# A change to a kernel

A Trainium2 kernel in raw Bass. Each change is traced through the code before it is run; then its result is given, and at the end why.

## The inputs

From the reference program:

~~~python
kernel_name = 'mk_macaron_d1_jaxref_r8_2dbc9f'
~~~

The reference program's inputs, by name, type and shape:

~~~text
L0_attn_q: float32 [2, 512, 512]
L0_attn_w_qkv: float32 [6144, 512]
L0_attn_w_dense: float32 [512, 4096]
L0_ffn_gate_w: float32 [16, 512]
L0_ffn_w_gate_up: float32 [16, 256, 512]
L0_ffn_w_down: float32 [16, 512, 128]
L0_ffn_shared_w_gate_up: float32 [1024, 512]
L0_ffn_shared_w_down: float32 [512, 512]
~~~

## The kernel

This version passes the check below. Parts that the changes do not touch are left out, as marked.

~~~python
from contextlib import ExitStack
from collections import namedtuple
import concourse.bass as bass
from concourse import mybir
F32 = mybir.dt.float32
F32R = mybir.dt.float32r
U32 = mybir.dt.uint32
I32 = mybir.dt.int32
ALU = mybir.AluOpType
ACT = mybir.ActivationFunctionType
AX_X = mybir.AxisListType.X
P = 128
BATCH, SEQ, HID = 2, 512, 512
TOK = BATCH * SEQ
TT = TOK // P
HC = HID // P
NEXP, INTER = 16, 128
NSH = 4
HALF = TT // BATCH
SLOTS = NSH * BATCH
BEFORE = 4
TILES = (2 * TOK + NEXP * (P - 1)) // P
WORDS = TILES // 4 + 1
FIRST_BANKS = range(0, 2)
LAST_BANKS = range(2, 4)
EARLY_TILES = 9
LOADED_HALF = NEXP // 2 * 16
LOADED_ALL = NEXP * 16
ROUNDED = 12582912.0
DOWN_ORDER = (0, 1, 2, 3, 4, 6, 5, 7)
DOWN_AT = {s: DOWN_ORDER.index(s) for s in DOWN_ORDER}
RING = 4
GU = HC * 2 * INTER
FRONT = 2 * INTER
FW = GU + HID
WGU_AT = 20 * GU
HELD_BACK = WGU_AT // FW
KV, G, D = 8, 4, 128
ST = SEQ // P
SCORE_SCALE = float(D) ** -0.5
MASKED = -1.0e30
EPS = 1e-5
TRI = [P * i * (i + 1) // 2 for i in range(ST + 1)]
COL = [0, 512, 896, 1152]
PARTS = ((0, 0), (0, 1), (1, 0))
PRODUCTS = ("a11", "s2", "s3", "a22", "a12", "s1", "s4")
WEIGHT = {"a11": "b11", "s2": "t2", "s3": "t3", "a22": "t4", "a12": "b21", "s1": "t1", "s4": "b22"}
BLOCK = {"a11": (0, 0), "s2": (0, 1), "s3": (1, 1), "a22": (1, 0), "a12": (0, 0), "s1": (1, 1), "s4": (0, 1)}
FRESH = ("a11", "a12", "s1")
NP = len(PRODUCTS)
LEFT = ("a11", "a12", "a22", "s2", "s1", "s3", "s4")
RIGHT = ("b11", "t2", "t3", "t1", "t4", "b21", "b22")
SUMS = ("s3", "s1", "s2", "s4")
DONE = (-8, -7, -5, -3, -1, 0, 2, 4)
LAST = ("a11", "a12", "s2", "s1", "s3", "s4", "a22")
AHEAD_TILES = (2, 3)
LAST_BANK = {"a11": 3, "s2": 3, "s3": 3, "a22": 3, "a12": 2, "s1": 5, "s4": 5}
def build(nc, x_in, ffn_w, gate_w, wq, wkv, wd, out):
    keep = ExitStack()
    with keep:
        def sb(name, shape, dt, stack=keep):
            return stack.enter_context(nc.sbuf_tensor(name, shape, dt))
        def pair(name, shape, stack=keep):
            return [sb(f"{name}_hi", shape, F32R, stack), sb(f"{name}_lo", shape, F32R, stack)]
        def sem(name):
            return keep.enter_context(nc.semaphore(name))
        def sems(prefix, names):
            return namedtuple("Sems", names)(*[sem(f"{prefix}_{n}") for n in names.split()])
        bank = [keep.enter_context(nc.psum_tensor(f"bank{i}", [P, 512], F32)) for i in range(8)]
# ... lines 70 to 85 left out
        earlier = sb("earlier", [P, NEXP, NEXP], F32)
# ... lines 87 to 133 left out
        with ExitStack() as st:
# ... lines 135 to 152 left out
            def left_block(i, parities):
                block = pair(f"left0_{i}_{len(parities)}{parities[0]}", [P, 2 * P], st)
                for b in parities:
                    left0[b][i] = block
            for i in ("a22", "s3"):
                left_block(i, (0, 1))
            for i in ("a12", "s1", "s4"):
                left_block(i, (0,))
            for i in ("a11", "s2"):
                left_block(i, (0, 1))
            left_block("a12", (1,))
            vT = sb("vT", [P, SEQ], F32, st)
            vv = [pair(f"vv{b}", [P, ST - 1, D], st) for b in range(2)]
# ... lines 166 to 180 left out
        x_rows = nc.dram_tensor("x_rows", [TILES * P, HID], F32).ap()
        y_rows = nc.dram_tensor("y_rows", [TILES * P, HID], F32).ap()
        loaded = sems("loaded", "x0 x1 x2 x3 gate q kv d")
        consts = sems("consts", "mem ident below earlier counts fold ranks zero causal0 causal")
        NORMS = 3
# ... lines 186 to 199 left out
        att = sems("att", "w_hi w_lo proj_mm proj_hi proj_out s_mm masked exp inv normed t_mm t_hi t_lo "
                          "pv_mm o_mm added v_first left_hi left_lo left_sum right_hi right_lo right_sum")
        stored = sem("stored")
        def wait(eng, s, value):
            if isinstance(value, int) and value <= 0:
                return
            eng.wait_ge(s, value)
# ... lines 207 to 209 left out
        def ab_of(s):
            return ab[0 if s == SLOTS - 1 else s % 2]
        def gate_weights(e):
            return wgu_odd if e % 2 else wgu
        def down_weights(e):
            return wdn_late if e == NSH - 1 else wdn
        def norm_bank(n, t):
            if n == 1:
                return t
            return 1 if (n, t) == (2, 1) else 4 + t % 4
        def copies(n, k, count):
            return 16 * (n * len(range(k, TILES, RING)) + count)
        def places(eng, it, loads=False):
            word = eng.value_load(tile_w[0:1, bass.ds(it, 1)], min_val=0, max_val=NEXP ** (RING + 2) - 1)
            at = [(word >> 4 * k & NEXP - 1) * FW for k in range(RING + 2)]
            if not loads:
                return at, None
            late = [(word >> 4 * (k - 1) if k else word << 4) & LOADED_HALF for k in range(RING + 2)]
            return at, [e + LOADED_HALF for e in late]
        def tile_steps(step):
            for j in range(TILES + 1):
                step(j // RING, j % RING)
        def next_word(it, k):
            return k == RING - 1 and it < TILES // RING
        def exists(s, first, last):
            return first <= s <= last if isinstance(s, int) else True
        def att_slots(eng, slot):
            for k in range(8):
                slot(0, k)
            with eng.Fori(1, KV - 1) as g:
                for k in range(8):
                    slot(g, k)
            for k in range(8 + 1):
                slot(KV - 1, k)
        def att_tail(slot, first, last):
            for k in range(8 + first, 8 + last + 1):
                slot(KV - 1, k)
        UNITS = KV * BATCH * G
        def products(g, k):
            u = 8 * g + k
            if isinstance(u, int) and u > UNITS:
# ... lines 251 to 253 left out
                return []
            if not exists(u, 5, UNITS):
                return []
            first = 2 * ((k - 5) % 4)
# ... lines 258 to 260 left out
        def quad_of(g, k):
            return 2 * g + (k - 5) // 4
        def left(i, head_pair, b):
            return left1[i] if head_pair else left0[b][i]
        def last_read(i, g, k, head_pair):
            quad = 2 * g + (k - 1) // 4
            b = (k - 1) // 4 % 2
            back = 1 if head_pair or left0[0][i] is left0[1][i] else 2
            return NP * (quad - back) + PRODUCTS.index(i) + 1
        def evacuated(g, k):
            quad, r = 2 * g + k // 4, k % 4
            if r == 0:
                return att.left_lo, 2 * NP * (quad - 1) + NP + 1
            if r == 1:
                return att.left_sum, 2 * len(SUMS) * quad
            if r == 2:
                return att.left_lo, 2 * NP * quad + 1
            return att.left_sum, 2 * len(SUMS) * quad + len(SUMS)
        PROJ_AHEAD = 4
        QPOS = (0, 1, 3, 5)
        def qpos(u, r, among=QPOS):
            return r if isinstance(u, int) and u >= UNITS - G else among[r]
        XPOS = (None, 2, 4, 6)
        def first_cuts(cut, first=0, last=2 + G):
            flat = "p c d -> p (c d)"
            for n, (w, raw) in enumerate([(wks, raw_kv[:, 0]), (wvs, raw_kv[:, 1])]
                                         + [(wqs[r], raw_q[:, r]) for r in range(G)]):
                if first <= n < last:
                    cut(w[0][:].rearrange(flat), w[1][:].rearrange(flat), raw.rearrange(flat), n + 1)
        def cuts(g, k, cut):
            flat = "p c d -> p (c d)"
            base = 6 + 6 * g
            if exists(8 * g + k, 0, UNITS - 9):
                if k == 3:
                    cut(wks[0][:].rearrange(flat), wks[1][:].rearrange(flat), raw_kv[:, 0].rearrange(flat), base + 1)
                    cut(wvs[0][:].rearrange(flat), wvs[1][:].rearrange(flat), raw_kv[:, 1].rearrange(flat), base + 2)
                if 4 <= k <= 7:
                    r = k - 4
                    cut(wqs[r][0][:].rearrange(flat), wqs[r][1][:].rearrange(flat), raw_q[:, r].rearrange(flat),
                        base + 3 + r)
# ... lines 301 to 303 left out
            def load_x(pair_at):
                s = (loaded.x0, loaded.x1, loaded.x2, loaded.x3)[pair_at]
                part = slice(2 * pair_at, 2 * pair_at + 2)
                sp.dma_start(x[:, part, :], xv[:, part, :]).then_inc(s, 16)
            def load_shared(n, e):
                f = ffn[n]
                if e >= 2:
                    sp.wait_ge(f.dn_hi, e - 1)
                    sp.wait_ge(f.dn_lo, e - 1)
                sp.dma_start(raw_w[e % 2][:], ffn_w[NEXP + e]).then_inc(raw_loaded[e % 2], 16)
            def load_tile(n, it, k):
                j = 4 * it + k
                wait(sp, moe[n].x_mm, j - RING + 1)
                sp.dma_start(xn[:, k, :], x_rows[bass.ds(j * P, P), :]).then_inc(tile_in[k], 16)
            def store_tile(n, it, k):
                j = 4 * it + k
                sp.wait_ge(moe[n].y_out, j + 1)
                sp.dma_start(y_rows[bass.ds(j * P, P), :], xn[:, RING + k, :]).then_inc(tile_out[k], 16)
# ... lines 322 to 340 left out
                def load_expert(e):
                    if e == HELD_BACK:
                        sp.wait_ge(ffn[n].u_mm, 4)
                    sp.dma_start(experts[:, e * FW:(e + 1) * FW], ffn_w[e]).then_inc(moe[n].weights, 16)
                def first_half_there():
                    sp.wait_ge(moe[n].weights, LOADED_HALF)
                def some(*experts_at):
                    if n == 0:
                        for e in experts_at:
                            load_expert(e)
# ... lines 351 to 440 left out
            def low_gu(n, e):
                pool.wait_ge(ffn[n].gu_hi, e + 1)
                w = gate_weights(e)
                nc.gpsimd.tensor_tensor(w[1][:].rearrange("p c k i -> p (c k i)"), raw_w[e % 2][:, 0:GU],
                                        w[0][:].bitcast(F32).rearrange("p c k i -> p (c k i)"),
                                        ALU.subtract).then_inc(ffn[n].gu_lo, 1)
            def low_dn(n, e):
                pool.wait_ge(ffn[n].dn_hi, e + 1)
                nc.gpsimd.tensor_tensor(wdn[1][:], raw_w[e % 2][:, GU:FW], wdn[0][:].bitcast(F32),
                                        ALU.subtract).then_inc(ffn[n].dn_lo, 1)
            def routed(n):
                base = n * TILES
                def back(par, at, count):
                    pool.wait_ge(tile_part.back_hi, base + count)
                    nc.gpsimd.tensor_tensor(tback[par][1][:], experts[:, bass.ds(at + FRONT, GU - FRONT)],
                                            tback[par][0][:].bitcast(F32),
                                            ALU.subtract).then_inc(tile_part.back_lo, 1)
                def step(it, k):
                    nonlocal at
                    j, par = 4 * it + k, k % 2
                    if j <= TILES - 2:
                        back(1 - par, at[k + 2], j + 2)
                    if next_word(it, k):
                        at, _ = places(pool, it + 1)
# ... lines 465 to 507 left out
                def low(i):
                    n = RIGHT.index(i)
                    pool.wait_ge(att.right_hi, NP * g + n + 1)
                    if i in ("t1", "t2", "t3", "t4"):
                        pool.wait_ge(att.right_sum, 4 * g + ("t1", "t3", "t2", "t4").index(i) + 1)
                    nc.gpsimd.tensor_tensor(right[i][1][:], raw_b[i], right[i][0][:].bitcast(F32),
                                            ALU.subtract).then_inc(att.right_lo, 1)
                def combined(i, a, b):
                    nc.gpsimd.tensor_tensor(raw_b[i], raw_b[a], raw_b[b], ALU.subtract).then_inc(att.right_sum, 1)
# ... lines 517 to 533 left out
            def low_part(hi, lo, raw, count):
                wait(pool, att.w_hi, count)
                nc.gpsimd.tensor_tensor(lo, raw, hi.bitcast(F32), ALU.subtract).then_inc(att.w_lo, 1)
# ... lines 537 to 546 left out
        def _(act):
            def roots(n, h):
                act.wait_ge(norm[n].var, 2 * h + 1 if n == 2 else h + 1)
                part = slice(HALF * h, HALF * h + HALF)
                nc.scalar.activation(root[:, part], rvar[:, part], ACT.Sqrt).then_inc(norm[n].root, 1)
            def scaled(n, h):
                act.wait_ge(norm[n].var, 2 * h + 2)
                for t in range(HALF * h, HALF * h + HALF):
                    nc.scalar.activation(xn[:, t, :], x[:, t, :], ACT.Identity, bias=newt[:, t:t + 1],
                                         scale=rstd[:, t:t + 1]).then_inc(norm[n].mul, 1)
            def turned_norm(n, h):
                for t in range(HALF * h, HALF * h + HALF):
                    act.wait_ge(norm[n].transposed, t + 1)
                    nc.scalar.activation(xnT[0][:, :, t * P:(t + 1) * P],
                                         bank[norm_bank(n, t)][:].rearrange("p (c t) -> p c t", c=HC),
                                         ACT.Copy).then_inc(norm[n].hi, 1)
            def router(n):
                for b in range(BATCH):
                    act.wait_ge(route[n].logits, b + 1)
                    nc.scalar.activation(logT[b], bank[1 + 2 * b][0:2 * NEXP, :],
                                         ACT.Copy).then_inc(route[n].out, 1)
            def weigh(n):
                act.wait_ge(route[n].sub, 1)
                nc.scalar.activation(ratio[:], below_top[:], ACT.Exp).then_inc(route[n].exp, 1)
            def cut_gu(n, e):
                f = ffn[n]
                act.wait_ge(raw_loaded[e % 2], 16 * (n * NSH // 2 + e // 2 + 1))
                wait(act, f.u_mm, 2 * (e - 1))
                if e == NSH - 1:
                    act.wait_ge(moe[n].y_mm, TILES)
                nc.scalar.activation(gate_weights(e)[0][:].rearrange("p c k i -> p (c k i)"), raw_w[e % 2][:, 0:GU],
                                     ACT.Copy).then_inc(f.gu_hi, 1)
            def cut_dn(n, e):
                f = ffn[n]
                if e < NSH - 1:
                    wait(act, f.d_mm, 4 * 2 * e)
                nc.scalar.activation(down_weights(e)[0][:], raw_w[e % 2][:, GU:FW], ACT.Copy).then_inc(f.dn_hi, 1)
            def gate(n, s):
                f = ffn[n]
                act.wait_ge(f.g_mm, s + 1)
                wait(act, f.act_lo, s - 1)
                if s == 1:
                    act.wait_ge(route[n].turned, 1)
                nc.scalar.activation(sg[s % 2][:], bank[s % 2][:], ACT.Silu).then_inc(f.silu, 1)
            def high(n, s):
                f = ffn[n]
                act.wait_ge(f.mul, s + 1)
                wait(act, f.d_mm, 4 * (s - 1))
                nc.scalar.activation(ab_of(s)[0][:], sg[s % 2][:], ACT.Copy).then_inc(f.act_hi, 1)
            def shared(n, first, last):
                for s in range(first, last):
                    if s % 2 and s // 2 + 1 < NSH:
                        cut_gu(n, s // 2 + 1)
                    gate(n, s)
                    if s == SLOTS - 3:
                        cut_dn(n, NSH - 1)
                    high(n, s)
                    if s == 2:
                        cut_dn(n, 1)
# ... lines 606 to 608 left out
                def turned(par, count):
                    act.wait_ge(m.x_mm, count)
                    nc.scalar.activation(xT[par][0][:].rearrange("p c t -> p (c t)"), bank[2 + par][:],
                                         ACT.Copy).then_inc(m.x_out, 1)
                def front(at):
                    nc.scalar.activation(tfront[0][:], experts[:, bass.ds(at, FRONT)],
                                         ACT.Copy).then_inc(tile_part.front_hi, 1)
                def back(par, at, there):
                    act.wait_ge(m.weights, there)
                    nc.scalar.activation(tback[par][0][:], experts[:, bass.ds(at + FRONT, GU - FRONT)],
                                         ACT.Copy).then_inc(tile_part.back_hi, 1)
# ... lines 620 to 648 left out
            def high_part(hi, lo, raw, count):
                nc.scalar.activation(hi, raw, ACT.Copy).then_inc(att.w_hi, 1)
            def attention():
                def high_parts(g, k):
                    u = 8 * g + k
                    if k == 3 and exists(u, 0, UNITS - 9):
                        act.wait_ge(loaded.kv, 16 * (g + 2))
                        act.wait_ge(att.proj_mm, PROJ_AHEAD + 7 * (2 * g) + XPOS[2] + 1)
                    if 4 <= k <= 7 and exists(u, 0, UNITS - 9):
                        act.wait_ge(loaded.q, 16 * (g + 2))
                        act.wait_ge(att.proj_mm, PROJ_AHEAD + 7 * (2 * g + (k - 1) // 4) + QPOS[(k - 1) % 4] + 1)
                    for i in {2: ("b11",), 3: ("t2", "t3"), 4: ("t1",), 5: ("t4", "b21"), 6: ("b22",)}.get(k, ()):
                        right_hi(g, i)
                    cuts(g, k, high_part)
                def right_hi(g, i):
                    if i == "b11":
                        act.wait_ge(loaded.d, 16 * (g + 1))
                    if i in ("t1", "t2", "t3", "t4"):
                        act.wait_ge(att.right_sum, 4 * g + ("t1", "t3", "t2", "t4").index(i) + 1)
                    used = {w: n for n, w in enumerate(WEIGHT[p] for p in PRODUCTS)}[i]
                    wait(act, att.o_mm, NP * (2 * g - 1) + used + 1)
                    nc.scalar.activation(right[i][0][:], raw_b[i], ACT.Copy).then_inc(att.right_hi, 1)
                def left_hi(g, k, i, src):
                    head_pair, b = ((k - 1) // 2) % 2, (k - 1) // 4 % 2
                    quad = 2 * g + (k - 1) // 4
                    if i in SUMS:
                        act.wait_ge(att.left_sum, len(SUMS) * (2 * quad + head_pair) + SUMS.index(i) + 1)
                    wait(act, att.o_mm, last_read(i, g, k, head_pair))
                    nc.scalar.activation(left(i, head_pair, b)[0][:], src, ACT.Copy).then_inc(att.left_hi, 1)
                def heads(g, k):
                    u = 8 * g + k
                    act.wait_ge(att.pv_mm, u)
                    if k % 2:
                        wait(act, att.left_lo, NP * (4 * g + k // 2))
                        nc.scalar.activation(first_o[:], bank[1][:], ACT.Copy)
                        left_hi(g, k, "a11", bank[1][:, 0:2 * P])
                    else:
                        left_hi(g, k, "a12", bank[1][:, 0:2 * P])
                        left_hi(g, k, "a22", bank[1][:, 2 * P:])
                        left_hi(g, k, "s2", first_o[:, 0:2 * P])
                        left_hi(g, k, "s1", first_o[:, 2 * P:])
                        left_hi(g, k, "s3", o_diff[:])
                def turned_hi(u, n, lo_col, hi_col, b):
                    act.wait_ge(att.t_mm, 3 * u + n + 1)
                    if n == 0:
                        wait(act, att.pv_mm, u)
                    if n == 2:
                        nc.scalar.activation(pT_last[:], bank[b][:, hi_col - lo_col:hi_col - lo_col + P], ACT.Copy)
                    nc.scalar.activation(pT[0][:, lo_col:hi_col], bank[b][:, 0:hi_col - lo_col],
                                         ACT.Copy).then_inc(att.t_hi, 1)
                def query(src):
                    nc.scalar.activation(q_first[:], src[:, 0:P], ACT.Copy)
                    nc.scalar.activation(qT[0][:, P:], src[:, P:], ACT.Copy).then_inc(att.proj_hi, 1)
                def key(b):
                    nc.scalar.activation(k_first[b][:], bank[0][:, 0:P], ACT.Copy)
                    nc.scalar.activation(kT[b][0][:], bank[0][:], ACT.Copy).then_inc(att.proj_hi, 1)
                def value(b):
                    nc.scalar.activation(v_last[b][:], bank[0][:, 3 * P:], ACT.Copy)
                    nc.scalar.activation(vv[b][0][:, 0:3, :].rearrange("p c d -> p (c d)"), bank[0][:, 0:3 * P],
                                         ACT.Copy).then_inc(att.proj_hi, 1)
# ... lines 709 to 804 left out
        def _(dve):
# ... lines 806 to 810 left out
                def then(ins):
                    count[0] += 1
                    ins.then_inc(norm_chain, 1)
                    dve.wait_ge(norm_chain, count[0])
# ... lines 815 to 837 left out
            def statistics_ahead():
                dve.wait_ge(att.added, NP * (2 * KV - 1) - 1)
                for t in AHEAD_TILES:
                    nc.vector.bn_stats(stats[:, t, :], x[:, t, :]).then_inc(norm_chain, 1)
# ... lines 842 to 852 left out
                    return
                for t in range(HALF * h, HALF * h + HALF):
                    nc.vector.tensor_scalar(xn[:, t, :], x[:, t, :], mv[:, t, 0:1], rstd[:, t:t + 1], ALU.subtract,
                                            ALU.mult).then_inc(s.mul, 1)
            def normalise(n, h):
                scaled(n, h, statistics(n, h))
            def turned_norm(n, h, first=0, last=HALF):
                s = norm[n]
                for t in range(HALF * h + first, HALF * h + last):
                    dve.wait_ge(s.hi, t + 1)
                    nc.vector.tensor_tensor(xnT[1][:, :, t * P:(t + 1) * P],
                                            bank[norm_bank(n, t)][:].rearrange("p (c t) -> p c t", c=HC),
                                            xnT[0][:, :, t * P:(t + 1) * P].bitcast(F32),
                                            ALU.subtract).then_inc(s.lo, 1)
            def router(n):
                s = route[n]
                count = [0]
                def then(ins):
                    count[0] += 1
                    ins.then_inc(s.chain, 1)
                    dve.wait_ge(s.chain, count[0])
                logits = bank[7][:, 0:TT * NEXP].rearrange("p (t e) -> p t e", e=NEXP)
                dve.wait_ge(s.turned, 1)
                then(nc.vector.tensor_copy(scores[:], logits))
                for t in range(TT):
                    last = nc.vector.max(top8[:, t, :], scores[:, t, :])
                then(last)
                for t in range(TT):
                    last = nc.vector.max_index(idx8[:, t, :], top8[:, t, :], scores[:, t, :])
                then(last)
                then(nc.vector.tensor_copy(idxf[:], idx8[:]))
                dve.wait_ge(consts.counts, 1)
                for m in range(2):
                    then(nc.vector.tensor_tensor(hot[:, m], counts[:, 0:NEXP].unsqueeze(1).to_broadcast([P, TT, NEXP]),
                                                 idxf[:, :, m:m + 1].to_broadcast([P, TT, NEXP]), ALU.is_equal))
                nc.vector.tensor_tensor(chosen[:], hot[:, 0], hot[:, 1], ALU.add).then_inc(s.chosen, 1)
                nc.vector.tensor_tensor(below_top[:], top8[:, :, 1], top8[:, :, 0], ALU.subtract).then_inc(s.sub, 1)
                return then
            def place(n, then):
                s = route[n]
                rank = bank[2][:, 0:TT * NEXP].rearrange("p (t e) -> p t e", e=NEXP)
                total = bank[2][:, TT * NEXP:(TT + 1) * NEXP]
                dve.wait_ge(s.ranked, 1)
                then(nc.vector.tensor_scalar(ntile[:], total, 1.0 / P, (P - 1) / (2.0 * P), ALU.mult, ALU.add))
                then(nc.vector.tensor_scalar(ntile[:], ntile[:], ROUNDED, -ROUNDED, ALU.add, ALU.add))
                then(nc.vector.tensor_tensor(wide[:, 0:NEXP, :], earlier[:],
                                             ntile[:].unsqueeze(1).to_broadcast([P, NEXP, NEXP]), ALU.mult))
                then(nc.vector.tensor_reduce(ahead[:], wide[:, 0:NEXP, :], AX_X, ALU.add))
                nc.vector.tensor_tensor(upto[:], ahead[:], ntile[:], ALU.add)
                then(nc.vector.scalar_tensor_tensor(out=spot[:], in0=ahead[:].unsqueeze(1).to_broadcast([P, TT, NEXP]),
                                                    scalar=float(P), in1=rank, op0=ALU.mult, op1=ALU.add))
                then(nc.vector.tensor_tensor(hot[:], hot[:], spot[:].unsqueeze(1).to_broadcast([P, 2, TT, NEXP]),
                                             ALU.mult))
                then(nc.vector.tensor_reduce(rowf[:], hot[:], AX_X, ALU.add))
                nc.vector.tensor_copy(rows[:].rearrange("p t m -> p m t"), rowf[:]).then_inc(s.rows, 1)
            def tabulate(n, then):
                s = route[n]
                then(nc.vector.tensor_tensor(wide[0:1], counts[0:1].unsqueeze(2).to_broadcast([1, TILES + 3, NEXP]),
                                             upto[0:1].unsqueeze(1).to_broadcast([1, TILES + 3, NEXP]), ALU.is_gt))
                then(nc.vector.tensor_reduce(tilef[:], wide[0:1], AX_X, ALU.add))
                then(nc.vector.tensor_scalar(tilef[:], tilef[:], float(NEXP - 1), None, ALU.min))
                span = RING * (WORDS - 1) + 1
                then(nc.vector.tensor_copy(wordf[:], tilef[:, 0:span:RING]))
                for m in range(1, RING + 2):
                    then(nc.vector.scalar_tensor_tensor(out=wordf[:], in0=tilef[:, m:m + span:RING],
                                                        scalar=float(NEXP ** m), in1=wordf[:], op0=ALU.mult,
                                                        op1=ALU.add))
                then(nc.vector.tensor_copy(tile_w[:], wordf[:]))
                dve.wait_ge(s.exp, 1)
                then(nc.vector.tensor_scalar(tsum[:], ratio[:], 2.0, 2.0, ALU.mult, ALU.add))
                then(nc.vector.reciprocal(wtop[:, :, 0], tsum[:]))
                nc.vector.tensor_tensor(wtop[:, :, 1], wtop[:, :, 0], ratio[:], ALU.mult).then_inc(s.table, 1)
            def low_gu(n, e):
                dve.wait_ge(ffn[n].gu_hi, e + 1)
                w = gate_weights(e)
                nc.vector.tensor_tensor(w[1][:].rearrange("p c k i -> p (c k i)"), raw_w[e % 2][:, 0:GU],
                                        w[0][:].bitcast(F32).rearrange("p c k i -> p (c k i)"),
                                        ALU.subtract).then_inc(ffn[n].gu_lo, 1)
            def low_dn(n, e):
                dve.wait_ge(ffn[n].dn_hi, e + 1)
                w = down_weights(e)
                nc.vector.tensor_tensor(w[1][:], raw_w[e % 2][:, GU:FW], w[0][:].bitcast(F32),
                                        ALU.subtract).then_inc(ffn[n].dn_lo, 1)
            def add_down(n, s, tiles=range(HALF)):
                f = ffn[n]
                for t in tiles:
                    tile = HALF * (s % 2) + t
                    dve.wait_ge(f.d_mm, HALF * DOWN_AT[s] + t + 1)
                    if s < BEFORE:
                        wait(dve, f.added, HALF * (s - 2) + t + 1)
                    else:
                        dve.wait_ge(moe[n].added, 8 * (s % 2) + 4 * (t // 2) + 3 + t % 2)
                    nc.vector.scalar_tensor_tensor(out=x[:, tile, :], in0=bank[4 + t][:], scalar=0.5,
                                                   in1=x[:, tile, :], op0=ALU.mult, op1=ALU.add).then_inc(f.added, 1)
            def multiply(n, s):
                f = ffn[n]
                dve.wait_ge(f.silu, s + 1)
                dve.wait_ge(f.u_mm, s + 1)
                nc.vector.tensor_tensor(sg[s % 2][:], sg[s % 2][:], bank[2 + s % 2][:], ALU.mult).then_inc(f.mul, 1)
            def low(n, s):
                f = ffn[n]
                dve.wait_ge(f.act_hi, s + 1)
                nc.vector.tensor_tensor(ab_of(s)[1][:], sg[s % 2][:], ab_of(s)[0][:].bitcast(F32),
                                        ALU.subtract).then_inc(f.act_lo, 1)
            def shared(n, first, last):
                for s in range(first, last):
                    if s == 1:
                        low_gu(n, 1)
                    if s % 2 and s != 1 and s // 2 + 1 < NSH:
                        low_gu(n, s // 2 + 1)
                    multiply(n, s)
                    low(n, s)
                    if s:
                        add_down(n, s - 1)
                    if s == 2:
                        low_dn(n, 1)
            def routed(n):
                m = moe[n]
                base = n * TILES
                def turned(par, count):
                    dve.wait_ge(m.x_out, count)
                    nc.vector.tensor_tensor(xT[par][1][:].rearrange("p c t -> p (c t)"), bank[2 + par][:],
                                            xT[par][0][:].bitcast(F32).rearrange("p c t -> p (c t)"),
                                            ALU.subtract).then_inc(tile_part.x_lo, 1)
                def front(at, count):
                    dve.wait_ge(tile_part.front_hi, base + count)
                    nc.vector.tensor_tensor(tfront[1][:], experts[:, bass.ds(at, FRONT)],
                                            tfront[0][:].bitcast(F32), ALU.subtract).then_inc(tile_part.front_lo, 1)
                def step(it, k):
                    nonlocal at
                    j, par = 4 * it + k, k % 2
                    if exists(j, 0, TILES - 2):
                        turned(1 - par, j + 2)
                        front(at[k + 2], j + 2)
                    if exists(j, 0, TILES - 1):
                        dve.wait_ge(m.silu, j + 1)
                        nc.vector.tensor_tensor(ht[:], ht[:], bank[par][:, INTER:2 * INTER],
                                                ALU.mult).then_inc(m.mul, 1)
                    if j == 0:
                        add_down(n, BEFORE - 1, LAST_BANKS)
                    if exists(j, 1, TILES):
                        dve.wait_ge(m.y_mm, j)
                        if exists(j, RING + 1, TILES):
                            dve.wait_ge(tile_out[(k - 1) % 4], copies(n, (k - 1) % 4, it + (k - 1) // 4))
                        nc.vector.tensor_copy(xn[:, RING + (k - 1) % 4, :], bank[6 + 1 - par][:]).then_inc(m.y_out, 1)
                    if next_word(it, k):
                        at, _ = places(dve, it + 1)
                dve.wait_ge(route[n].table, 1)
                at, _ = places(dve, 0)
                front(at[1], 1)
                turned(0, 1)
                add_down(n, BEFORE - 1, FIRST_BANKS)
                dve.wait_ge(route[n].scattered, 2 * TT * 16)
                tile_steps(step)
            def combine(n, t):
                for m in range(2):
                    for tile in (t, t + 1):
                        if m == 0:
                            dve.wait_ge(gathered[tile], 2 * 16 * (n + 1))
                            dve.wait_ge(ffn[n].added, HALF * BEFORE)
                        wait(dve, moe[n].added, 2 * t + 2 * m - 1 + tile - t)
                        nc.vector.scalar_tensor_tensor(out=x[:, tile, :], in0=yg[:, tile, m, :],
                                                       scalar=wtop[:, tile, m:m + 1], in1=x[:, tile, :],
                                                       op0=ALU.mult, op1=ALU.add).then_inc(moe[n].added, 1)
            def attention():
                def turned_lo(u, n, lo_col, hi_col, b):
                    dve.wait_ge(att.t_hi, 3 * u + n + 1)
                    nc.vector.tensor_tensor(pT[1][:, lo_col:hi_col], bank[b][:, 0:hi_col - lo_col],
                                            pT[0][:, lo_col:hi_col].bitcast(F32), ALU.subtract).then_inc(att.t_lo, 1)
                def low(dst, src, hi, s):
                    nc.vector.tensor_tensor(dst, src, hi.bitcast(F32), ALU.subtract).then_inc(s, 1)
                def add_product(product, b):
                    i, before, o_bank = product
                    half, c = BLOCK[i]
                    part = x[:, 4 * b + 2 * half:4 * b + 2 * half + 2, c * (HID // 2):(c + 1) * (HID // 2)]
                    dve.wait_ge(att.o_mm, before + 1)
                    if isinstance(before, int) and before >= NP * (2 * KV - 1):
                        for p in [p for p in LAST[:LAST.index(i)] if BLOCK[p] == BLOCK[i]][-1:]:
                            dve.wait_ge(att.added, NP * (2 * KV - 1) + LAST.index(p) + 1)
                    nc.vector.tensor_tensor(part, o_bank[:].rearrange("p (t c) -> p t c", t=2), part,
                                            ALU.add).then_inc(att.added, 1)
                def left_lo(g, k, i, src):
                    head_pair, b = ((k - 1) // 2) % 2, (k - 1) // 4 % 2
                    quad = 2 * g + (k - 1) // 4
                    dve.wait_ge(att.left_hi, NP * (2 * quad + head_pair) + LEFT.index(i) + 1)
                    if i in SUMS:
                        dve.wait_ge(att.left_sum, len(SUMS) * (2 * quad + head_pair) + SUMS.index(i) + 1)
                    block = left(i, head_pair, b)
                    nc.vector.tensor_tensor(block[1][:], src, block[0][:].bitcast(F32),
                                            ALU.subtract).then_inc(att.left_lo, 1)
                def left_sum(dst, a, z, op):
                    nc.vector.tensor_tensor(dst, a, z, op).then_inc(att.left_sum, 1)
                def heads(g, k):
                    u = 8 * g + k
                    dve.wait_ge(att.pv_mm, u)
                    if k % 2:
                        left_lo(g, k, "a11", bank[1][:, 0:2 * P])
                        return
                    first, second = first_o[:, 0:2 * P], first_o[:, 2 * P:]
                    done = len(SUMS) * (4 * g + k // 2 - 1)
                    dve.wait_ge(att.left_hi, NP * (4 * g + k // 2 - 1) + 1)
                    left_sum(o_diff[:], first, second, ALU.subtract)
                    dve.wait_ge(att.left_hi, NP * (4 * g + k // 2 - 1) + LEFT.index("a22") + 1)
                    left_sum(second, bank[1][:, 2 * P:], second, ALU.add)
                    left_lo(g, k, "a12", bank[1][:, 0:2 * P])
                    dve.wait_ge(att.left_sum, done + 2)
                    left_sum(first, second, first, ALU.subtract)
                    left_lo(g, k, "a22", bank[1][:, 2 * P:])
                norm_then = None
                def slot(g, k):
                    nonlocal norm_then
                    u, par, r, b = 8 * g + k, k % 2, k % 4, (k // 4) % 2
                    quad = 2 * g + k // 4
                    if exists(u, 0, UNITS - 1):
                        for n, (i, bk, c) in enumerate(((3, 3, 0), (2, 4, 0), (0, 4, 384), (1, 5, 0))):
                            if n != 2:
                                dve.wait_ge(att.s_mm, 3 * u + (0, 1, 1, 2)[n] + 1)
                                nc.vector.memset(idle[:, n:n + 1], 0.0)
                            w = P * (i + 1)
                            nc.vector.tensor_tensor_reduce(sp_[par][:, TRI[i]:TRI[i + 1]], bank[bk][:, c:c + w],
                                                           causal[:, 512 - w:512], -SCORE_SCALE, 3.0e38, ALU.add,
                                                           ALU.min, nmax[par][:, i:i + 1]).then_inc(att.masked, 1)
                    late = r in (1, 3) and exists(u, 3, UNITS + 1)
                    todo = products(g, k)
                    if isinstance(u, int) and u == UNITS:
                        add_product(todo[-1], b=0)
                        todo = products(g, k + 1)
                    if exists(u, 1, UNITS):
                        turned_lo(u - 1, 0, COL[0], COL[1], 6)
                        turned_lo(u - 1, 1, COL[1], COL[2], 7)
                    if r and todo and exists(u, 0, UNITS):
                        add_product(todo.pop(0), b=(k - 5) // 4 % 2)
                    if late:
                        left_lo(g, k - 1, "s2", first_o[:, 0:2 * P])
                        left_sum(first_o[:, 0:2 * P], bank[1][:, 0:2 * P], first_o[:, 0:2 * P], ALU.subtract)
                    if isinstance(u, int) and u == UNITS:
                        add_product(todo[0], b=1)
                        todo = []
                    if isinstance(u, int) and u > UNITS:
                        adds = {product[0]: product for product in todo}
                        left_lo(g, k - 1, "s1", first_o[:, 2 * P:])
                        scaled(2, 0, norm_then)
                        add_product(adds["a12"], b=1)
                        add_product(adds["s2"], b=1)
                        left_lo(g, k - 1, "s3", o_diff[:])
                        add_product(adds["s1"], b=1)
                        left_lo(g, k - 1, "s4", first_o[:, 0:2 * P])
                        turned_norm(2, 0, 0, 2)
                        add_product(adds["s3"], b=1)
                        turned_norm(2, 0, 2, HALF)
                        add_product(adds["s4"], b=1)
                        norm_then = statistics(2, 1, lambda: add_product(adds["a22"], b=1))
                        return
                    if exists(u, 0, UNITS - 1):
                        dve.wait_ge(att.exp, 4 * u + 4)
                        nc.vector.reciprocal(pinv[par][:], psumr[par][:]).then_inc(att.inv, 1)
                    if exists(u, 1, UNITS):
                        turned_lo(u - 1, 2, COL[2], COL[3], 6)
                    if isinstance(u, int) and u == 0:
                        dve.wait_ge(att.proj_hi, 4)
                        low(qT[1][:, P:], bank[2][:, P:], qT[0][:, P:], att.proj_out)
                        dve.wait_ge(att.proj_hi, 5)
                        low(kT[1][1][:], bank[0][:], kT[1][0][:], att.proj_out)
                    elif exists(u, 0, UNITS - 2):
                        turns = 2 if isinstance(u, int) and u == 1 else qpos(u, r, (0, 1, 3, 4))
                        dve.wait_ge(att.proj_hi, 3 + 6 * quad + turns + 1)
                        low(qT[1][:, P:], bank[0][:, P:], qT[0][:, P:], att.proj_out)
                    if isinstance(u, int) and u == UNITS - 1:
                        add_product(todo.pop(0), b=0)
                    if late:
                        left_lo(g, k - 1, "s1", first_o[:, 2 * P:])
                        left_lo(g, k - 1, "s3", o_diff[:])
                        left_lo(g, k - 1, "s4", first_o[:, 0:2 * P])
                    for product in todo:
                        add_product(product, b=(k - 5) // 4 % 2)
                    if isinstance(u, int) and u == UNITS - 1:
                        statistics_ahead()
                    if isinstance(u, int) and u == UNITS:
                        norm_then = statistics(2, 0, lambda: heads(g, k))
                    elif exists(u, 1, UNITS):
                        heads(g, k)
                    if exists(u, 2, UNITS - 5):
                        if r == 1:
                            dve.wait_ge(att.proj_hi, 3 + 6 * quad + 2 + 1)
                            low(kT[1 - b][1][:], bank[0][:], kT[1 - b][0][:], att.proj_out)
                        if r == 2:
                            dve.wait_ge(att.proj_mm, PROJ_AHEAD + 7 * quad + XPOS[2] + 1)
                            nc.vector.tensor_copy(vT[:], bank[0][:]).then_inc(att.proj_out, 1)
                        if r == 3:
                            dve.wait_ge(att.proj_hi, 3 + 6 * quad + 5 + 1)
                            low(vv[1 - b][1][:, 0:3, :].rearrange("p c d -> p (c d)"), bank[0][:, 0:3 * P],
                                vv[1 - b][0][:, 0:3, :].rearrange("p c d -> p (c d)"), att.proj_out)
                dve.wait_ge(consts.causal, 1)
                dve.wait_ge(att.proj_hi, 1)
                low(kT[0][1][:], bank[0][:], kT[0][0][:], att.proj_out)
                then = statistics(1, 1)
                dve.wait_ge(att.proj_hi, 2)
                low(qT[1][:, P:], bank[1][:, P:], qT[0][:, P:], att.proj_out)
                scaled(1, 1, then)
                dve.wait_ge(att.proj_hi, 3)
                nc.vector.tensor_tensor(vv[0][1][:, 0:3, :].rearrange("p c d -> p (c d)"), bank[0][:, 0:3 * P],
                                        vv[0][0][:, 0:3, :].bitcast(F32).rearrange("p c d -> p (c d)"),
                                        ALU.subtract).then_inc(att.proj_out, 2)
                turned_norm(1, 1)
                att_slots(dve, slot)
                att_tail(slot, 1, 1)
                return norm_then
            def feed_forward(n, norm_then):
                if n == 0:
                    normalise(2 * n, 0)
                    turned_norm(2 * n, 0)
                    low_gu(n, 0)
                    normalise(2 * n, 1)
                else:
                    scaled(2 * n, 1, norm_then)
                if n == 0:
                    dve.wait_ge(once.gate_hi, 1)
                    nc.vector.tensor_tensor(gw[:, :, 1, :], gw_raw[:], gw[:, :, 0, :].bitcast(F32),
                                            ALU.subtract).then_inc(once.gate_lo, 1)
                turned_norm(2 * n, 1)
                low_dn(n, 0)
                shared(n, 0, 1)
                then = router(n)
                place(n, then)
                shared(n, 1, 2)
                tabulate(n, then)
                shared(n, 2, BEFORE)
                multiply(n, BEFORE)
                routed(n)
                low(n, BEFORE)
                low_gu(n, NSH - 1)
                multiply(n, BEFORE + 1)
                low(n, BEFORE + 1)
                dve.wait_ge(ffn[n].dn_lo, NSH - 1)
                low_dn(n, NSH - 1)
                combine(n, 0)
                multiply(n, SLOTS - 2)
                low(n, SLOTS - 2)
                combine(n, 2)
                add_down(n, SLOTS - 2)
            feed_forward(0, None)
            then = statistics(1, 0)
            multiply(0, SLOTS - 1)
            scaled(1, 0, then)
            low(0, SLOTS - 1)
            turned_norm(1, 0)
            combine(0, 4)
            combine(0, 6)
            add_down(0, SLOTS - 1)
            feed_forward(1, attention())
            multiply(1, SLOTS - 1)
            low(1, SLOTS - 1)
            combine(1, 4)
            combine(1, 6)
            add_down(1, SLOTS - 1)
        @block.tensor
        def _(pe):
            def turn_norm(n, h):
                if n == 0:
                    pe.wait_ge(consts.ident, 1)
                for t in range(HALF * h, HALF * h + HALF):
                    pe.wait_ge(norm[n].mul, t + 1)
                    if n != 1:
                        wait(pe, norm[n].lo, t - 3)
                    for c in range(HC):
                        last = nc.tensor.transpose(bank[norm_bank(n, t)][:, c * P:(c + 1) * P], xn[:, t, c * P:(c + 1) * P],
                                                   ident[:])
                    last.then_inc(norm[n].transposed, 1)
            def router(n):
                if n == 0:
                    pe.wait_ge(once.gate_lo, 1)
                    pe.wait_ge(consts.fold, 2)
                for b in range(BATCH):
                    pe.wait_ge(norm[2 * n].lo, HALF * (b + 1))
                    for c in range(HC):
                        nc.tensor.matmul(bank[1 + 2 * b][0:2 * NEXP, :], gw[:, c].rearrange("p a e -> p (a e)"),
                                         xnT[0][:, c, b * SEQ:(b + 1) * SEQ],
                                         start=(c == 0), stop=False, skip_group_check=True)
                        last = nc.tensor.matmul(bank[1 + 2 * b][0:NEXP, :], gw[:, c, 0, :],
                                                xnT[1][:, c, b * SEQ:(b + 1) * SEQ],
                                                start=False, stop=(c == HC - 1), skip_group_check=True)
                    last.then_inc(route[n].logits, 1)
                for t in range(TT):
                    if t % HALF == 0:
                        pe.wait_ge(route[n].out, t // HALF + 1)
                    last = nc.tensor.matmul(bank[7][:, t * NEXP:(t + 1) * NEXP],
                                            logT[t // HALF][:, t % HALF * P:(t % HALF + 1) * P], fold[:],
                                            start=True, stop=True)
                last.then_inc(route[n].turned, 1)
            def first_gate_up(n):
                f = ffn[n]
                for m, (a, b) in enumerate(PARTS):
                    if m == 0:
                        pe.wait_ge(f.gu_hi, 1)
                        pe.wait_ge(norm[2 * n].hi, HALF)
                    elif m == 1:
                        pe.wait_ge(norm[2 * n].lo, HALF)
                    else:
                        pe.wait_ge(f.gu_lo, 1)
                    for half, done in ((0, f.g_mm), (1, f.u_mm)):
                        if n == 1 and m == 0:
                            if half == 0:
                                pe.wait_ge(att.added, NP * (2 * KV - 1))
                            else:
                                pe.wait_ge(att.added, NP * (2 * KV - 1) + LAST.index("a12") + 1)
                        for c in range(HC):
                            last = nc.tensor.matmul(bank[2 * half][:], gate_weights(0)[a][:, c, half, :], xnT[b][:, c, 0:SEQ],
# ... lines 1260 to 1280 left out
            def down(n, s, tiles=range(HALF)):
# ... lines 1282 to 1286 left out
                for t in tiles:
                    if not second:
                        wait(pe, f.added, HALF * (s - 1) + t + 1)
                    if s == 0 and t == 3:
                        pe.wait_ge(route[n].chosen, 1)
                    for m, (a, b) in enumerate(PARTS):
                        last = nc.tensor.matmul(bank[4 + t][:], ab_of(s)[a][:, t * P:(t + 1) * P],
                                                w[b][:], start=(m == 0 and not second), stop=(m == 2 and not first),
                                                skip_group_check=True)
                    last.then_inc(f.d_mm, 1)
# ... lines 1297 to 1309 left out
            def turn(n, k, it, par, count):
                pe.wait_ge(tile_in[k], copies(n, k, it + 1))
                wait(pe, tile_part.x_lo, n * TILES + count - 2)
                for c in range(HC):
                    last = nc.tensor.transpose(bank[2 + par][:, c * P:(c + 1) * P], xn[:, k, c * P:(c + 1) * P],
                                               ident[:])
                last.then_inc(moe[n].x_mm, 1)
# ... lines 1317 to 1319 left out
                def turn_hidden(j, par):
                    pe.wait_ge(m.mul, j)
                    if isinstance(j, int) and j <= 2:
                        pe.wait_ge(ffn[n].added, HALF * (BEFORE - 1) + j)
                    wait(pe, m.h_out, j - 1)
                    nc.tensor.transpose(bank[4 + 1 - par][:, 0:P], ht[:], ident[:]).then_inc(m.h_mm, 1)
# ... lines 1326 to 1362 left out
            def attention():
                def project(w, b, before, into=bank[0]):
                    wait(pe, att.proj_out, before)
                    m = 0
                    for c in range(HC):
                        for a, z in PARTS:
                            last = nc.tensor.matmul(into[:], w[a][:, c, :], xnT[z][:, c, b * SEQ:(b + 1) * SEQ],
                                                    start=(m == 0), stop=(m == 3 * HC - 1))
                            m += 1
                    last.then_inc(att.proj_mm, 1)
                def turn_value(before):
                    wait(pe, att.proj_out, before)
                    for j in range(ST):
                        last = nc.tensor.transpose(bank[0][:, j * P:(j + 1) * P], vT[:, j * P:(j + 1) * P], ident[:])
                    last.then_inc(att.proj_mm, 1)
                def turn(par, j, b, at):
                    for i in range(j, ST):
                        last = nc.tensor.transpose(bank[b][:, at + (i - j) * P:at + (i - j + 1) * P],
                                                   sp_[par][:, TRI[i] + j * P:TRI[i] + (j + 1) * P], ident[:])
                    return last
                def dense(product, g, k, head_pairs=(0, 1)):
# ... lines 1384 to 1386 left out
                    pe.wait_ge(att.right_lo, NP * (quad // 2 if isinstance(quad, int) else g - (k < 5)) + n + 1)
                    pe.wait_ge(att.left_lo, 2 * NP * quad + NP * head_pairs[-1] + LEFT.index(i) + 1)
                    fresh = i in FRESH
                    if isinstance(before, int) and before > NP * (2 * KV - 1):
                        chain = [p for p in LAST if LAST_BANK[p] == LAST_BANK[i] and LAST.index(p) < LAST.index(i)]
                        if chain:
                            pe.wait_ge(att.added, NP * (2 * KV - 1) + LAST.index(chain[-1]) + 1)
                        elif i == "a12":
                            pe.wait_ge(att.added, NP * (2 * KV - 2) + PRODUCTS.index("a12") + 1)
                        else:
                            pe.wait_ge(att.masked, 4 * UNITS)
                    elif not isinstance(before, int) or o_bank is bank[2] or i == "s4":
                        wait(pe, att.added, before)
                    for head_pair in head_pairs:
# ... lines 1401 to 1410 left out
                def slot(g, k):
# ... lines 1412 to 1436 left out
                    if isinstance(u, int) and u == UNITS:
                        dense(todo.pop(), g, k)
                        last_products = products(g, k + 1)
                        dense(last_products[LAST.index("a12")], g, k + 1, (0,))
                        dense(last_products[LAST.index("s1")], g, k + 1, (0,))
                    if exists(u, 1, UNITS):
# ... lines 1443 to 1462 left out
                    if isinstance(u, int) and u > UNITS:
                        dense(todo[LAST.index("s2")], g, k, (0,))
                        for product in todo[1:]:
                            if product[0] == "s3":
                                pe.wait_ge(att.left_sum, 4 * len(SUMS) * KV)
                                turn_norm(2, 0)
                            dense(product, g, k, (1,) if product[0] in ("a12", "s1", "s2") else (0, 1))
                        todo = []
                    if exists(u, 1, UNITS):
# ... lines 1472 to 1517 left out
            def keep_busy(count):
                for _ in range(count):
                    nc.tensor.transpose(bank[0][:, 0:P], ident[:], ident[:])
# ... lines 1521 to 1556 left out
def _layout(np, q, w_qkv, w_dense, gate, w_gate_up, w_down, sh_gate_up, sh_down):
    gu = w_gate_up.reshape(NEXP, 2, INTER, HC, P).transpose(0, 4, 3, 1, 2).reshape(NEXP, P, GU)
    sgu = sh_gate_up.reshape(2, NSH, INTER, HC, P).transpose(1, 4, 3, 0, 2).reshape(NSH, P, GU)
    dn = w_down.transpose(0, 2, 1)
    sdn = sh_down.reshape(HID, NSH, INTER).transpose(1, 2, 0)
    ffn_w = np.concatenate([np.concatenate([gu, dn], 2), np.concatenate([sgu, sdn], 2)], 0)
    gate_w = gate.reshape(NEXP, HC, P).transpose(2, 1, 0)
    nq = KV * G * D
    wq = w_qkv[:nq].reshape(KV, G, D, HC, P).transpose(0, 4, 1, 3, 2)
    wkv = w_qkv[nq:].reshape(2, KV, D, HC, P).transpose(1, 4, 0, 3, 2)
    wd = w_dense.reshape(HID, KV, G, D).transpose(1, 3, 2, 0)
    return dict(x=q.reshape(TOK, HID), ffn_w=ffn_w, gate_w=gate_w, wq=wq, wkv=wkv, wd=wd)
def kernel(**inputs):
# ... lines 1570 to 1577 left out
    for name, v in laid.items():
        arrays[f"in_{name}"] = np.ascontiguousarray(v)
        args.append(nc.dram_tensor(f"in_{name}", v.shape, mybir.dt.from_np(v.dtype), kind="ExternalInput").ap())
    out = nc.dram_tensor("out_x", (TOK, HID), F32, kind="ExternalOutput").ap()
# ... lines 1582 to 1585 left out
~~~

## The check

Each version is built for the chip and then run in the instruction-level simulator with its race detector on. The run must end, and the outputs must be finite and agree with the reference within bounds. A version can fail by a data race, a semaphore race, a deadlock, NaN or inf, wrong values, a read of memory that it has not written, or a refusal by the build. The simulator fills memory that was never written with NaN and refuses most reads of bytes that still belong to an earlier tile.

## Change 1, to the kernel above

~~~diff
--- before.py
+++ after.py
@@ -1053,8 +1053,12 @@
                     dve.wait_ge(att.left_hi, NP * (4 * g + k // 2 - 1) + 1)
                     left_sum(o_diff[:], first, second, ALU.subtract)
                     dve.wait_ge(att.left_hi, NP * (4 * g + k // 2 - 1) + LEFT.index("a22") + 1)
+                    last = isinstance(u, int) and u == UNITS
+                    if last:
+                        left_lo(g, k, "a12", bank[1][:, 0:2 * P])
                     left_sum(second, bank[1][:, 2 * P:], second, ALU.add)
-                    left_lo(g, k, "a12", bank[1][:, 0:2 * P])
+                    if not last:
+                        left_lo(g, k, "a12", bank[1][:, 0:2 * P])
                     dve.wait_ge(att.left_sum, done + 2)
                     left_sum(first, second, first, ALU.subtract)
                     left_lo(g, k, "a22", bank[1][:, 2 * P:])
~~~

### Trace

1. The single hunk, in the vector engine's `heads(g, k)`, even-k branch: a new Python name `last` is true when `u` is an int equal to `UNITS`. For that slot `left_lo(g, k, "a12", bank[1][:, 0:2 * P])` moves ahead of `left_sum(second, bank[1][:, 2 * P:], second, ALU.add)`. It touches `first_o`, `o_diff`, `bank[1]`, `left1["a12"]`, and `att.left_hi`, `att.left_lo`, `att.left_sum`.

2. Which trips change? `UNITS` = 8·2·4 = 64. For g = 0 and g = 7 `u` is an int; even k gives u = 2, 4, 6 and 56, 58, 60, 62, all with `last` false and the old order. Inside `Fori(1, KV - 1)` `u` is not an int, so `last` is false without evaluating the comparison. Only g = 7, k = 8 (u = 64) changes. It is reached through `statistics(2, 0, lambda: heads(g, k))`; the body of `statistics` is left out. The name `last` is not otherwise used in `heads`, so nothing is shadowed.

3. Numbers for g = 7, k = 8: `4 * g + k // 2 - 1` = 31, `done` = 4·31 = 124, NP·31 = 217. In `left_lo`: head_pair = (7 // 2) % 2 = 1, quad = 14 + 1 = 15, base NP·(30 + 1) = 217, agreeing with the above. New order on the vector queue:
 - wait `pv_mm` ≥ 64, wait `left_hi` ≥ 218
 - A: `o_diff = first - second`, `left_sum` → 125
 - wait `left_hi` ≥ 217 + 2 + 1 = 220
 - C: wait `left_hi` ≥ 219, a12 low part, `left_lo` → 219
 - B: `second = bank[1][:, 256:] + second`, `left_sum` → 126
 - wait `left_sum` ≥ 126
 - D: `first = second - first`, `left_sum` → 127
 - E: a22 low part, `left_lo` → 220

 The old order was A, B, C, wait, D, E.

4. Do semaphore counts change meaning? `left_sum` is still incremented by A, B, D in that order, matching `SUMS = ("s3", "s1", "s2", "s4")`: `left_hi(..., "s3")` waits for 125, "s1" for 126, "s2" for 127. `left_lo` is still a12 then a22, matching `LEFT`. B and C increment different semaphores, so every value names the same instruction as before.

5. Does C read anything too early? It reads `bank[1][:, 0:256]`, covered by `dve.wait_ge(att.pv_mm, u)`, and `block[0]`, written by the scalar `left_hi(g, k, "a12", ...)`, covered by its own wait for 219 and by the 220 wait just above. Its write to `left1["a12"][1]` must follow the tensor engine's earlier reads: `wait(act, att.o_mm, last_read(i, g, k, head_pair))` precedes the increment to 219, so that order arrives through `left_hi`.

6. PSUM bank conflict on `bank[1]`? The Trainium skill, "PSUM — Partial Sum Buffer", says two engines reading one bank and quadrant at once collide. The scalar reads of `bank[1]` in this slot are a12 (219) and a22 (220); the later s2, s1, s3 copies read SBUF. C stays below the wait for 220, so both scalar reads have completed before C or B start.

7. Read-after-write on the same engine? D reads `second`, written by B. Before, C stood between them; now B is directly followed by D. The Trainium skill, "VectorE: DVE Perf Modes", warns that consecutive vector instructions without a semaphore can read stale data. The line `dve.wait_ge(att.left_sum, done + 2)` waits for 126, which is B's completion increment, so D sees the new `second`. B still overwrites `second` after A reads it, as in the version before, which passes; C now stands in between.

8. Did any waiter use `left_lo` ≥ 219 as proof that B had finished? That implication is now lost, so the waiters are listed. In `dense`, the wait is 2·7·15 + 7·head_pair + index + 1; a12 with pair 1 waits for 219 and reads `left1["a12"]`, not `first_o`. It writes `LAST_BANK["a12"]` = bank 2, not the bank 1 that B reads. `evacuated` yields `left_lo` values 14·(quad − 1) + 8 or 14·quad + 1, that is 218 or 211 or 225, never 219. The scalar `heads` odd branch waits at multiples of 7. Bank 1 is next written by `turn_norm(2, 0)` (`norm_bank(2, 1)` = 1), behind `pe.wait_ge(att.left_sum, 4 * len(SUMS) * KV)` = 128, the s4 sum, issued after B. Parts of `dense`, `products` and the tensor `slot` are left out.

9. Deadlock? C's wait (219) is already met by the preceding wait for 220. B has no wait. In its `heads` the scalar engine reaches 220 needing only `pv_mm` and `o_mm`, neither changed; its wait for 127 comes afterwards and A, B, D all still issue. No cycle forms.

10. Values and legality: B and C share no written operand (C writes the a12 low block, B writes `first_o[:, 256:]`), so results are identical. No instruction, operand, or allocation is added.

11. Forecast: the swap exchanges two independent vector instructions in one slot. The riskiest new adjacency is D reading `second` right after B, closed by `dve.wait_ge(att.left_sum, done + 2)`. Next is the earlier `left_lo` = 219 releasing the a12 product while B still reads bank 1; that product goes to bank 2, and bank 1 is guarded by `left_sum` ≥ 128. The version is expected to pass.

Verdict before the run: it passes the check (chance of passing: 92 in 100).

### Result

The version passed the check.

## Why change 1 passed

A near version failed with a data race:

~~~text
PsumBankConflict: PSUM bank conflict (core 0): DVE READ(bank1) and the earlier Activation READ(bank1) both use PSUM bank 1, partitions 0-31, and nothing orders them: the earlier instruction is Activation instruction #1266 and engine DVE is only synchronized with Activation instructions through #1265.
Prior Instruction I-4196 : ACT Activation wait:S[att_o_mm]>=102 out=[dt.float32r@left1_a22_hi_set:[[256, 128], [1, 256]]] in=[dt.float32@bank1_set+256:[[512, 128], [1, 256]], 0, 1, 0] func=ActivationFunctionType.Copy  update:S[att_left_hi]++1
[cut]
~~~

From that version to this one:

~~~diff
--- before.py
+++ after.py
@@ -1051,10 +1051,10 @@
                     first, second = first_o[:, 0:2 * P], first_o[:, 2 * P:]
                     done = len(SUMS) * (4 * g + k // 2 - 1)
+                    dve.wait_ge(att.left_hi, NP * (4 * g + k // 2 - 1) + 1)
+                    left_sum(o_diff[:], first, second, ALU.subtract)
+                    dve.wait_ge(att.left_hi, NP * (4 * g + k // 2 - 1) + LEFT.index("a22") + 1)
                     last = isinstance(u, int) and u == UNITS
                     if last:
                         left_lo(g, k, "a12", bank[1][:, 0:2 * P])
-                    dve.wait_ge(att.left_hi, NP * (4 * g + k // 2 - 1) + 1)
-                    left_sum(o_diff[:], first, second, ALU.subtract)
-                    dve.wait_ge(att.left_hi, NP * (4 * g + k // 2 - 1) + LEFT.index("a22") + 1)
                     left_sum(second, bank[1][:, 2 * P:], second, ALU.add)
                     if not last:
~~~

The weak spot is the moved read of `bank[1][:, 0:2 * P]` in the last slot (u = 64). The deciding rule comes from the Trainium skill, "PSUM — Partial Sum Buffer": two engines on one bank and quadrant collide, read against read and at disjoint columns too. The message applies the same rule.

The scalar `heads` reads bank 1 twice in that slot, for a12 (`left_hi` → 219) and a22 (→ 220). The wait inside `left_lo` covers only 219. What keeps the change right is `dve.wait_ge(att.left_hi, NP * (4 * g + k // 2 - 1) + LEFT.index("a22") + 1)`, which is 7·31 + 2 + 1 = 220 and stays above the moved call.

The near version put `if last: left_lo(g, k, "a12", ...)` above that wait. Its message names I-4196, the copy from `bank1_set+256` into `left1_a22_hi_set`, with the vector engine synchronised through #1265, one short of #1266. Its wait `att_o_mm>=102` fits the last slot: 7·14 + 3 + 1 = 102. The vector instruction is cut from the message; the a12 low part is the only read of bank 1 that the diff moves across that wait. On a chip (not run) that page predicts a collision error for the near version if the two reads overlap in time; the simulator pass settles nothing about the chip.

The trace in hindsight. The forecast was right. Step 6 decided it: the moved read stays below the wait for 220; in the near version the read stood above that wait. Step 11 ranked other risks above this one.

Step 8 is loose in "218 or 211 or 225": `evacuated` gives 14·14 + 8 = 204 and 14·15 + 1 = 211 for quad 15, and 218 at u = 64; 225 needs u = 66, beyond the vector engine's last slot, 65, and the callers of `evacuated` are left out. "Never 219" holds.

Steps 2 and 8 rested on left-out lines (`statistics`, `products`, `dense`, the tensor `slot`). The pass settles, in the simulator only, that no waiter used `left_lo` ≥ 219 as proof that `second` was written.

To carry over. When a PSUM read moves earlier on one engine, list every earlier access of that bank and quadrant by the other engines, including reads of other columns, and check that what orders the read after each engine's last one, such as a wait that covers it, still stands above the moved instruction.
